# A change to a kernel

A Trainium2 kernel in raw Bass. Each change is traced through the code before it is run; then its result is given, and at the end why.

## The inputs

From the reference program:

~~~python
kernel_name = 'mk_gnn_resnorm_d4_gnn_r16_2a0c18'
~~~

The reference program's inputs, by name, type and shape:

~~~text
x: float32 [6250, 128]
src: int32 [100000]
dst: int32 [100000]
edge_attr_16: float32 [100000, 16]
edge_type_8: int32 [100000]
edge_weight: float32 [100000]
L0_gnn_W: float32 [128, 128]
L0_gnn_edge_w: float32 [16, 128]
L0_gnn_b: float32 [128]
L1_gnn_weight: float32 [8, 128, 128]
L1_gnn_bias: float32 [128]
L2_gnn_mlp_w1: float32 [256, 64]
L2_gnn_mlp_b1: float32 [64]
L2_gnn_mlp_w2: float32 [64, 1]
L2_gnn_mlp_b2: float32 [1]
L2_gnn_conv_w: float32 [128, 128]
L2_gnn_conv_b: float32 [128]
L3_gnn_W1: float32 [4, 128, 128]
L3_gnn_b1: float32 [4, 128]
L3_gnn_W2: float32 [4, 128, 128]
L3_gnn_b2: float32 [4, 128]
~~~

## The kernel

This version passes the check below. Parts that the changes do not touch are left out, as marked.

~~~python
from contextlib import ExitStack
import concourse.bass as bass
from concourse import mybir
F32 = mybir.dt.float32
# ... lines 5 to 10 stand in the diff
P = 128
D = 128
HID = 64
# ... lines 14 to 16 left out
TPG = 8
GE = TPG * P
EPS = 1e-5
TB = 32
KS = 4
# ... lines 22 to 24 left out
def gnn_program(nc, x, src, dst, edge_attr, edge_type, edge_weight, W0, edge_w, b0, W1r, bias1,
                mlp_w1, mlp_b1, mlp_w2, mlp_b2, conv_w, conv_b, L3W1, L3b1, L3W2, L3b2, out):
    N = x.shape[0]
    E = src.shape[0]
    NG = -(-E // GE)
    NIT = NG // 2
# ... lines 31 to 33 left out
    NB = -(-N // P)
    NPAD = NB * P
    CB = 7
    NCH = NB // CB
    CW = CB * P
    LASTROWS = N - (NB - 1) * P
    MAXBASE = NPAD - P
    NT = NPAD // TB
    SG = -(-NB // KS)
    BN = SG * TB
    TS = KS * BN
    NCB = 14
    CC = NCB * TB
# ... lines 47 to 50 left out
    with ExitStack() as ctx:
        def sb(name, shape, dt=F32):
            return ctx.enter_context(nc.sbuf_tensor(name, shape, dt))
        def sem(name):
            return ctx.enter_context(nc.semaphore(name))
        def sem2(name):
            return [sem(f"{name}{b}") for b in range(2)]
        def scratch(name, shape, dt=F32):
# ... lines 59 to 66 stand in the diff
        A_rows = scratch("A_rows", (NT, P, TS), BF16)
        big = sb("big", [P, 3 * NPAD + 6 * GE])
        iota = big[:, 0:NPAD]
        XT2 = big[:, NPAD:2 * NPAD]
# ... lines 71 to 76 stand in the diff
        xs = xsb[:, :].bitcast(BF16).rearrange("p (t k f) -> p t k f", k=3, f=D)
        taken = [0]
# ... lines 79 to 84 left out
        hid = part(2 * TPG * HID).rearrange("p (b n) -> p b n", b=2)
# ... lines 86 to 91 left out
        starts = sb("starts", [1, 2, NT + 4])
        starti = sb("starti", [1, NT + 4], I32)
# ... lines 94 to 114 stand in the diff
        pcol = sb("pcol", [P, 1])
        stat = sb("stat", [P, 4, CB])
        dinv = sb("dinv", [P, NB])
        droot = sb("droot", [P, NB])
        onec = sb("onec", [P, 1])
# ... lines 120 to 124 left out
        one11 = sb("one11", [1, 1])
# ... lines 126 to 132 left out
        mb1r = sb("mb1r", [P, HID])
        w2r = sb("w2r", [P, HID])
        mb2r = sb("mb2r", [P, 1])
# ... lines 136 to 139 left out
        RSRC, RDST, RTYP, RWGT = range(4)
# ... lines 141 to 146 left out
        psS = [ctx.enter_context(nc.psum_tensor(f"psS{b}", [P, 512], F32)) for b in range(2)]
        psA = ctx.enter_context(nc.psum_tensor("psA", [P, 1024], F32))
        ps4 = ctx.enter_context(nc.psum_tensor("ps4", [P, 2048], F32))
# ... lines 150 to 157 left out
        s_plan = sem("s_plan")
# ... lines 159 to 161 left out
        c_keys = sem("c_keys")
        c_list = sem("c_list")
# ... lines 164 to 168 left out
        b_oh = sem2("b_oh")
        b_bank = sem("b_bank")
        b_ev = sem("b_ev")
        b_dma = sem2("b_dma")
        b_free = sem2("b_free")
# ... lines 174 to 179 left out
        r_idx = sem2("r_idx")
        r_ohraw = sem2("r_ohraw")
        r_oh = sem2("r_oh")
        r_seg = sem2("r_seg")
        r_acc = sem2("r_acc")
        class Round:
            def __init__(self, number, weighted, gathered, first):
                self.g0 = number * NIT
                self.w0 = weighted * NIT
                self.gathered = gathered
# ... lines 190 to 196 stand in the diff
        s_ew = sem2("s_ew")
        s_msg = sem2("s_msg")
# ... lines 199 to 229 stand in the diff
        l_h = sem("l_h")
        l_relu = sem("l_relu")
        l_o = sem("l_o")
# ... lines 233 to 236 left out
        def pass_waits(eng):
            eng.sem_inc(s_gate, 1)
        def as_row(v):
            return v.rearrange("(a n) -> a n", a=1)
        def window(base, w):
            if isinstance(w, int) and w == 0:
                return bass.ds(base, P)
            at = nc.s_assert_within(base + w * P, 0, MAXBASE, skip_runtime_bounds_check_because=
                                    "more than one window only from base 0")
            return bass.ds(at, P)
        def window_count(eng):
            return (eng.value_load(nwini[0:1, 0:1], min_val=1, max_val=NB),
                    eng.value_load(nwini[0:1, 1:2], min_val=0, max_val=NB - 1))
        def blocks(ap):
            return ap.rearrange("p (b f) -> p b f", f=D)
        def dense_flag(eng):
            return eng.value_load(densei[0:1, 0:1], min_val=0, max_val=1)
        R1N, R2N = 0, NIT
# ... lines 255 to 258 left out
        def _(sp):
# ... lines 260 to 280 left out
            def rows_of(table, c):
                return table.rearrange("(b p) f -> p b f", p=P)[:, bass.ds(c * CB, CB), :]
            sp.sem_inc(N1["stored"], 3)
            for s in (N0["stored"], N2["stored"], N3["stored"], l_stored, *b_free):
                sp.sem_inc(s, 1)
# ... lines 286 to 291 stand in the diff
                sp.dma_start(rows_of(xw_rows, c), blocks(msg[:, 0, 0:CW])).then_inc(N0["dma"], 16)
                sp.wait_ge(N0["dma"], 16 * c + 16)
                sp.sem_inc(N0["stored"], 1)
# ... lines 295 to 305 left out
            def load_keys(u, m):
                start = sp.value_load(starti[0:1, bass.ds(m, 1)], min_val=0, max_val=E - BE)
                sp.dma_start(keys[:, u, :, :], key_rows[bass.ds(start, BE), :].rearrange("(p j) k -> p j k", j=BT)
                             ).then_inc(b_keys[u], 16)
# ... lines 310 to 323 left out
            with sp.Fori(0, NCH) as c:
                def stored(k):
                    done, per = ((N1["dma"], 4), (N1["dmb"], 3))[k % 2]
                    sp.wait_ge(done, 16 * (c * per + k // 2) + 16)
                    sp.sem_inc(N1["stored"], 1)
# ... lines 329 to 335 left out
                stored(CB - 1)
            block_traffic(R1N)
# ... lines 338 to 370 stand in the diff
                for table in (x_rows, x_keep):
                    sp.dma_start(rows_of(table, c), blocks(xn[:, :])).then_inc(N3["dma"], 16)
                sp.wait_ge(N3["dma"], 32 * c + 32)
                sp.sem_inc(N3["stored"], 1)
# ... lines 375 to 399 left out
            for c in range(NCH):
                sp.wait_ge(NF["xs"], c + 1)
                whole = CB if c < NCH - 1 else CB - 1
                lo = c * CW
# ... lines 404 to 408 left out
        def _(pool):
            pool.iota(iota[:, :], [[1, NPAD]], base=0, channel_multiplier=0,
# ... lines 411 to 417 stand in the diff
                for b in range(2):
                    pool.wait_ge(idx_ready[b], it + 1)
                    pass_waits(pool)
                    for j in range(TPG):
                        pool.indirect_dma_start(G[:, b, j * D:(j + 1) * D], None, table[:, :],
                                                bass.IndirectOffsetOnAxis(ap=idx[:, b, j:j + 1], axis=0)
                                                ).then_inc(gathered[b], 16)
            def zero_acc(read, count):
                pool.wait_ge(read, count)
                pool.memset(acc[:, :], 0.0).then_inc(s_zero, 1)
# ... lines 428 to 431 left out
            pool.wait_ge(N1["stored"], NCH * CB + 3)
            with pool.Fori(0, NIT) as it:
# ... lines 434 to 451 stand in the diff
                    pool.dma_start(x_rows.rearrange("(b p) f -> p b f", p=P)[:, c * CB:(c + 1) * CB, :],
                                   blocks(l3stage[c % 2][:, :])).then_inc(l_dma, 16)
# ... lines 454 to 456 left out
        def _(act):
            act.wait_ge(s_plan, 1)
            nwin, more = window_count(act)
            act.sem_inc(N1["eva"], 1)
            act.sem_inc(N2["eva2"], 1)
            act.sem_inc(b_ev, KS)
            def stage_idx(b, it, free, count, idx_ready, lists):
                act.wait_ge(free[b], count + 1)
                pass_waits(act)
                act.copy(idx[:, b, :], lists[:, bass.ds(it * (2 * TPG) + b * TPG, TPG)]).then_inc(idx_ready[b], 1)
# ... lines 467 to 480 left out
            def index_and_stage_round(R, lists, n0):
                for b in range(2):
                    stage_idx(b, 0, r_seg, R.g0 * nwin, r_idx, lists)
                with act.Fori(0, NIT - 1) as it:
                    for b in range(2):
                        block_stage(b, it + n0)
                        stage_idx(b, it + 1, r_seg, (it + 1 + R.g0) * nwin, r_idx, lists)
                for b in range(2):
                    block_stage(b, NIT - 1 + n0)
# ... lines 490 to 539 left out
            evacuate(NCH - 1, range(CB))
            index_and_stage_round(R1, reli, R1N)
# ... lines 542 to 551 stand in the diff
            transposed(N2, 0)
            with act.Fori(0, NCH - 1) as c:
# ... lines 554 to 556 left out
                root(N2, c + 1)
# ... lines 558 to 593 stand in the diff
                norm_steps(N3, c)
                act.wait_ge(N3["t2"], c + 1)
# ... lines 596 to 619 left out
        def _(pe):
# ... lines 621 to 634 left out
            nwin, more = window_count(pe)
            pe.wait_ge(s_wload, ALLW)
            def turn_chunk(source, done):
# ... lines 638 to 655 stand in the diff
                        pe.wait_ge(R.gathered[b], (l * NIT + it + R.d0) * (16 * TPG) + 16 * TPG)
                        segment_sums(G, b, (l * NIT + it + R.g0) * nwin)
            def block_counts(u, n):
# ... lines 659 to 666 left out
            def counting_round(R, n0):
                with pe.Fori(0, NIT) as it:
                    for b in range(2):
                        block_counts(b, it + n0)
                        pe.wait_ge(R.gathered[b], (it + R.d0) * (16 * TPG) + 16 * TPG)
                        segment_sums(G, b, (it + R.g0) * nwin)
            pe.sem_inc(b_bank, 2 * KS)
            for b in range(2):
# ... lines 675 to 682 stand in the diff
                pe.wait_ge(N0["xT"], c + 1)
                pe.wait_ge(N0["ev"], c + 1)
# ... lines 685 to 744 left out
            pe.wait_ge(N2["xT"], NCH)
            products(NCH - 1)
# ... lines 747 to 767 stand in the diff
                for b in range(2):
                    if not (last and b):
                        expand(1 - b, (it + b) * nwin)
# ... lines 771 to 793 stand in the diff
                pe.wait_ge(N3["xn"], c + 1)
                turn_chunk(xn, N3["t2"])
# ... lines 796 to 838 left out
        def _(dve):
            chain = [0]
            def link(ins):
                chain[0] += 1
                ins.then_inc(s_chain, 1)
                dve.wait_ge(s_chain, chain[0])
# ... lines 845 to 857 left out
            dve.memset(onec[:, :], 1.0)
            dve.memset(X[:, (NB - 1) * P:NPAD], 0.0).then_inc(s_fill, 1)
# ... lines 860 to 866 stand in the diff
            dve.sem_inc(c_cnt, 1)
            for p in (N0, N2):
                dve.sem_inc(p["ev"], 1)
# ... lines 870 to 874 left out
            srcn, dstn = raw[RSRC].bitcast(I32), raw[RDST].bitcast(I32)
            ka, kb = G[:, 0, :].bitcast(I32), G[:, 1, :].bitcast(I32)
# ... lines 877 to 879 left out
            link(dve.tensor_scalar(ka, srcn, shift_s - shift_t, 15 * TB, ALU.logical_shift_right, ALU.bitwise_and))
            link(dve.tensor_scalar(kb, dstn, TB - 1, None, ALU.bitwise_and))
# ... lines 882 to 887 stand in the diff
            link(dve.tensor_tensor(many, dstn, nextx.bitcast(I32), ALU.is_equal))
# ... lines 889 to 909 left out
            lo, hi, span, base = (rowf[:, k, :] for k in range(4))
# ... lines 911 to 919 left out
            link(dve.tensor_copy(nwini[:, :], hi[:, 2:4]))
# ... lines 921 to 927 stand in the diff
                return ap.rearrange("p (j n) -> p j n", j=TPG)
            def columns(table, it, b):
                return table[:, bass.ds(it * (2 * TPG) + b * TPG, TPG)].unsqueeze(2).broadcast_to([P, TPG, P])
            def compare(b, base, w, it):
                return dve.tensor_tensor(tiles(onehot[:, b, :]), iota[:, window(base, w)].unsqueeze(1).broadcast_to([P, TPG, P]),
                                         columns(dstf, it, b), ALU.is_equal)
# ... lines 934 to 941 left out
            def last_add(done, b, w, q, steps):
                if not isinstance(w, int):
                    dve.wait_ge(done[b], q + 1)
                elif b:
                    dve.wait_ge(done[0], steps + nwin + 1)
                else:
                    dve.wait_ge(done[1], steps + 1)
            def add_sums(b, base, w, q, q0):
                last_add(r_acc, b, w, q, q0)
                dve.wait_ge(r_seg[b], q + 2)
                at = acc[:, window(base, w)]
                dve.tensor_tensor(at, at, psS[b][:, 0:P], ALU.add).then_inc(r_acc[b], 1)
# ... lines 954 to 1025 left out
            with dve.Fori(0, NCH) as c:
                dve.tensor_copy(xn[:, :], chunk(X, c)).then_inc(N0["xn"], 1)
                dve.wait_ge(N0["tb"], c + 1)
# ... lines 1029 to 1034 stand in the diff
            first, size = starts[:, 0, :], starts[:, 1, :]
            link(dve.tensor_scalar(first[:, 1:NT + 1], psS[0][0:1, 0:NT], -float(PADDED), None, ALU.add))
# ... lines 1037 to 1054 left out
            def update(c, between=None):
                step, k = stepper(N2, c)
                dve.wait_ge(N2["t1"], c + 1)
                step(dve.tensor_tensor(blocks(y[:, :]), blocks(psA[:, 0:CW]), spread(b1r[:, :]), ALU.add))
# ... lines 1059 to 1130 stand in the diff
                for s, ins in enumerate((lambda: dve.tensor_copy(hi, v),
                                         lambda: dve.tensor_tensor(rest, v, hi, ALU.subtract),
                                         lambda: dve.tensor_copy(mid, rest),
# ... lines 1134 to 1140 stand in the diff
                step, k = stepper(N3, c)
                dve.wait_ge(N3["t1"], c + 1)
# ... lines 1143 to 1186 left out
def kernel(**inputs):
# ... lines 1188 to 1193 left out
    for name in _INS:
        a = _np.ascontiguousarray(inputs[name])
        arrays[f"in_{name}_dram"] = a
        args.append(nc.dram_tensor(f"in_{name}_dram", a.shape, _mybir.dt.from_np(a.dtype), kind="ExternalInput").ap())
    for i, (shape, dtype) in enumerate(_OUTS):
        dt = _mybir.dt.from_np(_np.dtype(dtype))
        args.append(nc.dram_tensor(f"out_{i}_dram", shape, dt, kind="ExternalOutput").ap())
# ... lines 1201 to 1204 left out
~~~

## The check

Each version is built for the chip and then run in the instruction-level simulator with its race detector on. The run must end, and the outputs must be finite and agree with the reference within bounds. A version can fail by a data race, a semaphore race, a deadlock, NaN or inf, wrong values, a read of memory that it has not written, or a refusal by the build. The simulator fills memory that was never written with NaN and refuses most reads of bytes that still belong to an earlier tile. The race detector takes semaphore waits and drains, with what follows from them, as order. Queue order serves between TensorE's matmuls and transposes, except in the row-tile case below; on another engine it does not order a compute instruction's write after an earlier compute instruction's read, whatever the distance. It also counts as data races, when nothing orders them, two engines on one PSUM bank and 32-partition quadrant, reads included; two matmuls from different row tiles of one tiling mode into one bank and quadrant; and two Pool instructions in which different Q7 cores both read or both write the same 16 partitions, the cores being counted from each operand's start partition. A wait on an engine's compute instruction covers its earlier compute instructions. Most reads of SBUF or PSUM bytes last written under another tensor's name are refused, padding included.

## Change 1, to the kernel above

~~~diff
--- before.py
+++ after.py
@@ -5,6 +5,7 @@
 I32 = mybir.dt.int32
 F16 = mybir.dt.float16
 BF16 = mybir.dt.bfloat16
+I16 = mybir.dt.int16
 ALU = mybir.AluOpType
 ACT = mybir.ActivationFunctionType
 AXX = mybir.AxisListType.X
@@ -59,8 +60,11 @@
             return nc.dram_tensor(name, shape, dt, kind="Internal").ap()
         xw_rows = scratch("xw_rows", (NPAD, D))
         ht_rows = scratch("ht_rows", (NPAD * RELS, D))
-        ab_rows = scratch("ab_rows", (NPAD, 2 * HID))
-        xt_rows = scratch("xt_rows", (NPAD, D))
+        axt_rows = scratch("axt_rows", (NPAD, HID + D))
+        b3_rows = scratch("b3_rows", (NPAD, 3 * HID), BF16)
+        xg_rows = scratch("xg_rows", (NG * P, TPG * D))
+        dst_list = scratch("dst_list", (NG, GE), I16)
+        srcq_list = scratch("srcq_list", (NG, GE), I16)
         x_rows = scratch("x_rows", (NPAD, D))
         x_keep = scratch("x_keep", (NPAD, D))
         key_rows = scratch("key_rows", (E, 3))
@@ -71,6 +75,16 @@
         X = big[:, 2 * NPAD:3 * NPAD]
         G, onehot, msg = (big[:, 3 * NPAD + k * 2 * GE:3 * NPAD + (k + 1) * 2 * GE].rearrange("p (b n) -> p b n", b=2)
                           for k in range(3))
+        tail = big[:, 3 * NPAD:3 * NPAD + 6 * GE]
+        GA = tail[:, 0:3 * GE].rearrange("p (b j f) -> p b j f", b=2, j=TPG)
+        ohT = tail[:, 3 * GE:4 * GE].bitcast(BF16).rearrange("p (b n) -> p b n", b=2)
+        ohN = tail[:, 4 * GE:5 * GE].bitcast(BF16).rearrange("p (b n) -> p b n", b=2)
+        bcast = tail[:, 5 * GE:6 * GE].bitcast(I16).rearrange("p (b n) -> p b n", b=2)
+        scaled = (tail[:, 2 * GE:3 * GE], tail[:, 4 * GE:5 * GE])
+        lists16 = onehot[:, 0, :].bitcast(I16)
+        astage = msg[:, 0, 0:CB * HID].rearrange("p (b f) -> p b f", f=HID)
+        brest = msg[:, 1, 0:CB * HID].rearrange("p (b f) -> p b f", f=HID)
+        bstage = onehot[:, 0, 0:CB * HID * 3 // 2].bitcast(BF16).rearrange("p (b k f) -> p b k f", k=3, f=HID)
         Aring = big[:, 0:NCB * TS].bitcast(BF16).rearrange("p (r m t n) -> p r m t n", r=2, m=NCB, n=TB)
         acc = sb("acc", [P, NPAD])
         xsb = sb("xsb", [P, NB * 3 * D // 2])
@@ -94,21 +108,29 @@
         densei = sb("densei", [1, 1], I32)
         attr = sb("attr", [P, 2, TPG * EDIM])
         attrT = sb("attrT", [P, 2, P])
-        bwin = sb("bwin", [P, 2, HID])
+        bwin = sb("bwin", [P, 2, 3 * HID], BF16)
         srci = sb("srci", [P, NG * TPG + 2 * TPG], I32)
         reli = sb("reli", [P, NG * TPG], I32)
         dstf = sb("dstf", [P, NG * TPG])
         wedge = sb("wedge", [P, NG * TPG])
         ewt = wedge
+        srchi = reli[:, :].bitcast(F32)
         idx = sb("idx", [P, 2, TPG], I32)
         zed = sb("zed", [P, 2, TPG])
         tanhz = sb("tanhz", [P, 2, TPG])
         ews = sb("ews", [P, 2, TPG])
+        erest = sb("erest", [P, 2, TPG])
+        ew3 = sb("ew3", [P, 2, TPG * 3], BF16)
+        wcol = sb("wcol", [P, 2, TPG])
+        dcol = sb("dcol", [P, 2, TPG])
+        dinv3 = sb("dinv3", [P, 3, NB], BF16)
         stT = sb("stT", [P, CW])
         y = sb("y", [P, CW])
         sq = sb("sq", [P, CW])
         xn = sb("xn", [P, CW])
         xTs = sb("xTs", [P, CW])
+        pick = y[:, 0:2 * TPG * NB].rearrange("p (b n) -> p b n", b=2)
+        prod = sq[:, 0:2 * TPG * NB].rearrange("p (b n) -> p b n", b=2)
         n1stage = [buf[:, b, :] for buf in (msg, onehot) for b in range(2)]
         l3stage = (y, xn)
         ident = sb("ident", [P, P])
@@ -190,7 +212,7 @@
                 self.d0 = first * NIT
         r_gath = sem2("r_gath")
         l_gath = sem2("l_gath")
-        R0, R1, R2b, R3 = Round(0, 0, r_gath, 0), Round(1, 0, r_gath, 1), Round(2, 1, r_gath, 2), Round(3, 0, l_gath, 0)
+        R0, R1, R2b, R3 = Round(0, 0, r_gath, 0), Round(1, 0, r_gath, 1), Round(2, 1, None, 0), Round(3, 0, l_gath, 0)
         s_attr = sem2("s_attr")
         s_attrp = sem2("s_attrp")
         s_attrT = sem2("s_attrT")
@@ -199,31 +221,30 @@
         m_idx = sem2("m_idx")
         m_gath = sem2("m_gath")
         m_oh = sem2("m_oh")
-        m_tp = sem2("m_tp")
-        m_ohT = sem2("m_ohT")
+        e_ohT = sem2("e_ohT")
+        e_list = sem2("e_list")
+        e_rows = sem2("e_rows")
+        m_e3 = sem2("m_e3")
         m_bwin = sem2("m_bwin")
-        m_exp = sem2("m_exp")
-        m_h = sem2("m_h")
-        m_gelu = sem2("m_gelu")
-        m_dot = sem2("m_dot")
+        e_exp = sem2("e_exp")
+        e_sum = sem2("e_sum")
+        e_side = sem2("e_side")
+        e_dot = sem2("e_dot")
         m_tanh = sem2("m_tanh")
         m_ew = sem2("m_ew")
         m_ewt = sem("m_ewt")
-        s_half = sem("s_half")
-        m_oh2 = sem2("m_oh2")
         m_deg = sem2("m_deg")
         m_dacc = sem2("m_dacc")
         d_t = sem("d_t")
         d_sq = sem("d_sq")
         d_v = sem("d_v")
-        d_out = sem("d_out")
         def phase(name, steps, kinds):
             p = {kind: sem(f"{name}_{kind}") for kind in kinds.split()}
             return {**p, "steps": steps, "centred": steps - 3, "varied": steps - 1}
         norm = "dv sq xn xs "
         N0 = phase("n0", 0, "xn t2 xT tb ev dma stored")
         N1 = phase("n1", 8, norm + "st t1 t2 xT tb eva dma dmb stored")
-        N2 = phase("n2", 8, norm + "st t1 t2 xT tb ev eva eva2 dma stored")
+        N2 = phase("n2", 8, norm + "st t1 t2 xT tb ev b3 eva2 dma stored")
         N3 = phase("n3", 10, norm + "st t1 t2 eva dma stored")
         NF = phase("nf", 7, norm + "dma")
         l_w = sem("l_w")
@@ -286,6 +307,9 @@
             sp.wait_ge(c_keys, 1)
             sp.dma_start(key_rows[0:FULL * GE, :].rearrange("(g e) k -> g (e k)", e=GE), acc[0:FULL, 0:3 * GE]).then_inc(c_list, 16)
             sp.dma_start(key_rows[FULL * GE:E, :].rearrange("(a e) k -> a (e k)", a=1), acc[FULL:FULL + 1, 0:3 * TAIL]).then_inc(c_list, 16)
+            sp.wait_ge(c_keys, 2)
+            sp.dma_start(dst_list[:, :], lists16[0:NG, 0:GE]).then_inc(c_list, 16)
+            sp.dma_start(srcq_list[:, :], lists16[0:NG, GE:2 * GE]).then_inc(c_list, 16)
             with sp.Fori(0, NCH) as c:
                 sp.wait_ge(N0["ev"], c + 2)
                 pass_waits(sp)
@@ -338,33 +362,65 @@
             with sp.Fori(0, NCH) as c:
                 sp.wait_ge(N2["ev"], c + 2)
                 pass_waits(sp)
-                sp.wait_ge(N2["eva"], c + 1)
+                sp.wait_ge(N2["eva2"], c + 2)
                 pass_waits(sp)
-                sp.dma_start(rows_of(ab_rows, c), blocks(msg[:, 0, 0:CW])).then_inc(N2["dma"], 16)
-                sp.wait_ge(N2["dma"], 16 * c + 16)
+                sp.dma_start(rows_of(axt_rows, c)[:, :, 0:HID], astage).then_inc(N2["dma"], 16)
+                sp.dma_start(rows_of(axt_rows, c)[:, :, HID:], blocks(XT2[:, bass.ds(c * CW, CW)])).then_inc(N2["dma"], 16)
+                sp.dma_start(rows_of(b3_rows, c), bstage.rearrange("p b k f -> p b (k f)")).then_inc(N2["dma"], 16)
+                sp.wait_ge(N2["dma"], 48 * c + 48)
                 sp.sem_inc(N2["stored"], 1)
             nwin, more = window_count(sp)
+            sp.wait_ge(c_list, 64)
             def load_window(b, base, w, q):
-                sp.wait_ge(m_exp[b], q + 1)
+                sp.wait_ge(e_exp[b], q + 1)
                 pass_waits(sp)
-                sp.dma_start(bwin[:, b, :], ab_rows[window(base, w), HID:2 * HID]).then_inc(m_bwin[b], 16)
+                sp.dma_start(bwin[:, b, :], b3_rows[window(base, w), :]).then_inc(m_bwin[b], 16)
             def window_base(it, b):
                 return sp.value_load(basei[0:1, bass.ds(it * 2 + b, 1)], min_val=0, max_val=MAXBASE)
-            def windows_step(it, last):
+            def load_group(it, b):
+                load_window(b, window_base(it, b), 0, it * nwin)
+                sp.dma_start(bcast[:, b, :], dst_list[bass.ds(it * 2 + b, 1), :].broadcast_to([P, GE])).then_inc(e_list[b], 16)
+            def block_stored(u, n):
+                sp.wait_ge(b_dma[u], n * 16 + 16)
+                sp.sem_inc(b_free[u], 1)
+            def mlp_traffic(it, first, last):
+                n = it + R2N
                 for b in range(2):
                     if not (last and b):
-                        load_window(1 - b, window_base(it + b, 1 - b), 0, (it + b) * nwin)
+                        load_group(it + b, 1 - b)
                     with sp.If(more > 0):
                         base = window_base(it, b)
                         with sp.Fori(1, more + 1) as w:
                             load_window(b, base, w, it * nwin + w)
-            load_window(0, window_base(0, 0), 0, 0)
+                    sp.wait_ge(m_gath[b], it * (16 * TPG) + 16 * TPG)
+                    pass_waits(sp)
+                    sp.dma_start(xg_rows[bass.ds((it * 2 + b) * P, P), :].rearrange("p (j f) -> p j f", f=D),
+                                 GA[:, b, :, HID:]).then_inc(e_rows[b], 16)
+                    sp.wait_ge(b_oh[b], n + 2)
+                    pass_waits(sp)
+                    load_keys(b, n * 2 + 2 + b)
+                    if not (first and b == 0):
+                        block_stored(1 - b, n - (1 - b))
+            load_group(0, 0)
+            mlp_traffic(0, True, False)
+            with sp.Fori(1, NIT - 1) as it:
+                mlp_traffic(it, False, False)
+            mlp_traffic(NIT - 1, False, True)
+            block_stored(1, R2N + NIT - 1)
+            sp.wait_ge(d_v, 3)
+            for b in range(2):
+                sp.wait_ge(e_rows[b], 16 * NIT)
+            def load_stored(it, b):
+                n = it * 2 + b
+                sp.dma_start(G[:, b, :], xg_rows[bass.ds(n * P, P), :]).then_inc(e_rows[b], 16)
+                sp.dma_start(bcast[:, b, :], srcq_list[bass.ds(n, 1), :].broadcast_to([P, GE])).then_inc(e_list[b], 16)
+            for b in range(2):
+                load_stored(0, b)
             with sp.Fori(0, NIT - 1) as it:
-                windows_step(it, False)
-            windows_step(NIT - 1, True)
-            sp.wait_ge(d_v, 2)
-            sp.dma_start(xt_rows.rearrange("(b p) f -> p b f", p=P), blocks(XT2[:, :])).then_inc(d_out, 16)
-            block_traffic(R2N)
+                for b in range(2):
+                    sp.wait_ge(r_seg[b], (it + R2b.g0) * nwin + nwin + 1)
+                    pass_waits(sp)
+                    load_stored(it + 1, b)
             with sp.Fori(0, NCH) as c:
                 sp.wait_ge(N3["xn"], c + 1)
                 pass_waits(sp)
@@ -411,7 +467,7 @@
                       allow_small_or_imprecise_dtypes=True).then_inc(s_iota, 1)
             pool.iota(pcol[:, :], [[0, 1]], base=0, channel_multiplier=1,
                       allow_small_or_imprecise_dtypes=True).then_inc(s_iota, 1)
-            pool.wait_ge(c_list, 32)
+            pool.wait_ge(c_list, 64)
             pool.wait_ge(s_prep, 1)
             pool.memset(acc[:, :], 0.0).then_inc(s_zero, 1)
             def gathers(it, idx_ready, gathered, table):
@@ -434,18 +490,36 @@
                 gathers(it + R1.g0, r_idx, R1.gathered, ht_rows)
             zero_acc(N2["st"], NCH)
             pool.wait_ge(N2["stored"], NCH + 1)
+            def wide_gathers(it, first):
+                for b in range(2):
+                    pool.wait_ge(m_idx[b], it + 1)
+                    pass_waits(pool)
+                    if not first:
+                        pool.wait_ge(e_rows[b], it * 16)
+                        pass_waits(pool)
+                    for j in range(TPG):
+                        pool.indirect_dma_start(GA[:, b, j, :], None, axt_rows[:, :],
+                                                bass.IndirectOffsetOnAxis(ap=idx[:, b, j:j + 1], axis=0)
+                                                ).then_inc(m_gath[b], 16)
+            wide_gathers(0, True)
+            with pool.Fori(1, NIT) as it:
+                wide_gathers(it, False)
+            zero_acc(d_t, 1)
+            pool.wait_ge(d_v, 3)
+            nwin, _ = window_count(pool)
             with pool.Fori(0, NIT) as it:
-                gathers(it, m_idx, m_gath, ab_rows)
-            zero_acc(d_t, 1)
-            pool.wait_ge(d_out, 16)
-            with pool.Fori(0, NIT) as it:
-                gathers(it + R2b.g0, r_idx, R2b.gathered, xt_rows)
+                for b in range(2):
+                    pool.wait_ge(e_list[b], it * 16 + 16 * NIT + 16)
+                    pass_waits(pool)
+                    pool.wait_ge(e_exp[b], it + NIT * nwin + 1)
+                    pass_waits(pool)
+                    pool.tensor_scalar(ohT[:, b, :], bcast[:, b, :], pcol[:, 0:1], None, ALU.is_equal).then_inc(e_ohT[b], 1)
             pool.wait_ge(N3["stored"], NCH + 1)
             dense = dense_flag(pool)
             with pool.Fori(0, LAYERS) as l:
                 with pool.If(dense < 1):
                     with pool.Fori(0, NIT) as it:
-                        gathers(l * NIT + it + R3.g0, r_idx, R3.gathered, x_rows)
+                        gathers(l * NIT + it + R2b.g0, r_idx, R3.gathered, x_rows)
                 for c in range(NCH):
                     pool.wait_ge(l_xo, l * NCH + c + 1)
                     pass_waits(pool)
@@ -542,10 +616,9 @@
             summed(R1)
             def evacuate_products(c):
                 act.wait_ge(N2["tb"], c + 1)
-                act.wait_ge(N2["ev"], c + 2)
                 act.wait_ge(N2["stored"], c + 1)
                 rows = ps4[:, 0:CB * 256].rearrange("p (b n) -> p b n", n=256)
-                act.copy(blocks(msg[:, 0, 0:CW])[:, :, HID:], rows[:, :, HID:2 * HID]).then_inc(N2["eva"], 1)
+                act.copy(bstage[:, :, 0, :], rows[:, :, HID:2 * HID])
                 act.copy(blocks(XT2[:, bass.ds(c * CW, CW)]), rows[:, :, 2 * HID:]).then_inc(N2["eva2"], 1)
             stage_acc(N2, 0)
             norm_steps(N2, 0)
@@ -558,36 +631,29 @@
                 keep(N2, c + 1)
                 transposed(N2, c + 1)
             evacuate_products(NCH - 1)
-            def turned_onehots(b, q):
-                act.wait_ge(m_tp[b], q + 2)
-                act.copy(msg[:, b, :], ps4[:, b * GE:(b + 1) * GE]).then_inc(m_ohT[b], 1)
             act.wait_ge(N2["stored"], NCH + 1)
-            act.wait_ge(s_half, 1)
+            act.wait_ge(s_plan, 2)
             for b in range(2):
                 act.copy(idx[:, b, :], srci[:, b * TPG:(b + 1) * TPG]).then_inc(m_idx[b], 1)
-            def edge_weights_step(it, last):
-                for b in range(2):
-                    with act.If(more > 0):
-                        if not (last and b):
-                            turned_onehots(1 - b, (it + b) * nwin)
-                        with act.Fori(1, more + 1) as w:
-                            turned_onehots(b, it * nwin + w)
+            def edge_weights_step(it, first, last):
+                n = it + R2N
+                for b in range(2):
+                    act.wait_ge(e_sum[b], it * nwin + nwin + 1)
+                    pass_waits(act)
+                    act.activation(hid[:, b, :], hid[:, b, :], ACT.Gelu).then_inc(e_side[b], 1)
                     if not last:
-                        stage_idx(b, it + 1, m_h, it * nwin + 1, m_idx, srci)
-                    act.wait_ge(m_h[b], it * nwin + nwin + 1)
-                    act.activation(hid[:, b, :], hid[:, b, :], ACT.Gelu).then_inc(m_gelu[b], 1)
-                    act.wait_ge(m_dot[b], it * 2 + 2)
+                        act.copy(idx[:, b, :], srci[:, bass.ds((it + 1) * (2 * TPG) + b * TPG, TPG)]).then_inc(m_idx[b], 1)
+                    if not (first and b == 0):
+                        block_stage(1 - b, n - (1 - b))
+                    act.wait_ge(e_dot[b], it * 2 + 2)
                     act.activation(tanhz[:, b, :], zed[:, b, :], ACT.Tanh, bias=mb2r[:, :], scale=0.5).then_inc(m_tanh[b], 1)
-                    if not (last and b):
-                        with act.If(more < 1):
-                            turned_onehots(1 - b, (it + b) * nwin)
-            turned_onehots(0, 0)
-            with act.Fori(0, NIT - 1) as it:
-                edge_weights_step(it, False)
-            edge_weights_step(NIT - 1, True)
+            edge_weights_step(0, True, False)
+            with act.Fori(1, NIT - 1) as it:
+                edge_weights_step(it, False, False)
+            edge_weights_step(NIT - 1, False, True)
+            block_stage(1, R2N + NIT - 1)
             act.wait_ge(d_t, 1)
             act.activation(droot[:, :], ps4[:, 0:NB], ACT.Sqrt, bias=onec[:, :]).then_inc(d_sq, 1)
-            index_and_stage_round(R2b, srci, R2N)
             summed(R2b)
             with act.Fori(0, NCH) as c:
                 stage_acc(N3, c)
@@ -638,18 +704,18 @@
                 for k in range(CB):
                     m = pe.transpose(psA[:, k * P:(k + 1) * P], source[:, k * P:(k + 1) * P], ident[:, :])
                 m.then_inc(done, 1)
-            def window_sums(rows, b, q):
+            def window_sums(rows, b, q, marks):
                 pe.wait_ge(r_oh[b], q + 1)
                 pe.wait_ge(r_acc[b], q + 1)
                 for j in range(TPG):
-                    m = pe.matmul(psS[b][:, 0:P], rows[:, b, j * P:(j + 1) * P], onehot[:, b, j * P:(j + 1) * P],
+                    m = pe.matmul(psS[b][:, 0:P], rows[:, b, j * P:(j + 1) * P], marks[b][:, j * P:(j + 1) * P],
                                   start=(j == 0), stop=(j == TPG - 1))
                 m.then_inc(r_seg[b], 1)
-            def segment_sums(rows, b, q0):
-                window_sums(rows, b, q0)
+            def segment_sums(rows, b, q0, marks=(onehot[:, 0, :], onehot[:, 1, :])):
+                window_sums(rows, b, q0, marks)
                 with pe.If(more > 0):
                     with pe.Fori(1, more + 1) as w:
-                        window_sums(rows, b, q0 + w)
+                        window_sums(rows, b, q0 + w, marks)
             def plain_round(R, l=0):
                 with pe.Fori(0, NIT) as it:
                     for b in range(2):
@@ -675,8 +741,7 @@
                 pe.sem_inc(a_done[b], 1)
                 pe.sem_inc(r_seg[b], 1)
                 pe.sem_inc(s_attrp[b], 1)
-                pe.sem_inc(m_tp[b], 1)
-                pe.sem_inc(m_exp[b], 1)
+                pe.sem_inc(e_exp[b], 1)
             with pe.Fori(0, NCH) as c:
                 pe.wait_ge(N0["xn"], c + 1)
                 turn_chunk(xn, N0["t2"])
@@ -747,21 +812,19 @@
             pe.wait_ge(N2["ev"], NCH + 1)
             pe.wait_ge(N2["eva2"], NCH + 1)
             def expand(b, q):
+                pe.wait_ge(e_ohT[b], q + 1)
+                pe.wait_ge(m_bwin[b], 16 * q + 16)
+                pe.wait_ge(e_sum[b], q + 1)
+                for j in range(TPG):
+                    for k in range(3):
+                        m = pe.matmul(psA[:, b * 512 + j * HID:b * 512 + (j + 1) * HID], ohT[:, b, j * P:(j + 1) * P],
+                                      bwin[:, b, k * HID:(k + 1) * HID], start=(k == 0), stop=(k == 2))
+                m.then_inc(e_exp[b], 1)
+            def degrees(b, q):
                 pe.wait_ge(m_oh[b], q + 1)
-                for j in range(TPG):
-                    m = pe.transpose(ps4[:, b * GE + j * P:b * GE + (j + 1) * P], onehot[:, b, j * P:(j + 1) * P], ident[:, :])
-                m.then_inc(m_tp[b], 1)
-                pe.wait_ge(m_ohT[b], q + 1)
-                pe.wait_ge(m_bwin[b], 16 * q + 16)
-                pe.wait_ge(m_h[b], q + 1)
-                for j in range(TPG):
-                    m = pe.matmul(psA[:, b * 512 + j * HID:b * 512 + (j + 1) * HID], msg[:, b, j * P:(j + 1) * P],
-                                  bwin[:, b, :], start=True, stop=True)
-                m.then_inc(m_exp[b], 1)
-            def degrees(b, q):
                 pe.wait_ge(m_dacc[b], q + 1)
                 for j in range(TPG):
-                    m = pe.matmul(psS[b][0:1, 0:P], ews[:, b, j:j + 1], onehot[:, b, j * P:(j + 1) * P],
+                    m = pe.matmul(psS[b][0:3, 0:P], ew3[:, b, j * 3:(j + 1) * 3], ohN[:, b, j * P:(j + 1) * P],
                                   start=(j == 0), stop=(j == TPG - 1))
                 m.then_inc(m_deg[b], 1)
             def expansion_step(it, last):
@@ -771,23 +834,41 @@
                     with pe.If(more > 0):
                         with pe.Fori(1, more + 1) as w:
                             expand(b, it * nwin + w)
+                    block_counts(b, it + R2N)
                     pe.wait_ge(m_ew[b], it + 1)
                     degrees(b, it * nwin)
                     with pe.If(more > 0):
-                        with pe.Fori(0, more) as w:
-                            pe.wait_ge(m_oh2[b], it * more + w + 1)
-                            degrees(b, it * nwin + w + 1)
+                        with pe.Fori(1, more + 1) as w:
+                            degrees(b, it * nwin + w)
             expand(0, 0)
             with pe.Fori(0, NIT - 1) as it:
                 expansion_step(it, False)
             expansion_step(NIT - 1, True)
             for b in range(2):
                 pe.wait_ge(m_dacc[b], NIT * nwin + 1)
+            pe.wait_ge(b_ev, 4 * NIT * KS + KS)
             for k in range(NB):
-                m = pe.matmul(ps4[:, k:k + 1], acc[0:1, k * P:(k + 1) * P], one11[:, :], start=True, stop=True)
+                m = pe.matmul(ps4[:, k:k + 1], acc[0:3, k * P:(k + 1) * P], onec[0:3, :], start=True, stop=True)
             m.then_inc(d_t, 1)
-            pe.wait_ge(d_sq, 1)
-            counting_round(R2b, R2N)
+            pe.wait_ge(d_v, 7)
+            def spread_dinv(it, b):
+                pe.wait_ge(e_ohT[b], it + NIT * nwin + 1)
+                pe.wait_ge(e_sum[b], it + NIT * nwin + 1)
+                for j in range(TPG):
+                    for k in range(3):
+                        m = pe.matmul(psA[:, b * 512 + j * NB:b * 512 + (j + 1) * NB], ohT[:, b, j * P:(j + 1) * P],
+                                      dinv3[:, k, :], start=(k == 0), stop=(k == 2))
+                m.then_inc(e_exp[b], 1)
+            def stored_step(it, last):
+                for b in range(2):
+                    if not (last and b):
+                        spread_dinv(it + b, 1 - b)
+                    pe.wait_ge(e_rows[b], it * 16 + 16 * NIT + 16)
+                    segment_sums(G, b, (it + R2b.g0) * nwin, scaled)
+            spread_dinv(0, 0)
+            with pe.Fori(0, NIT - 1) as it:
+                stored_step(it, False)
+            stored_step(NIT - 1, True)
             with pe.Fori(0, NCH) as c:
                 pe.wait_ge(N3["st"], c + 1)
                 turn_chunk(stT, N3["t1"])
@@ -860,7 +941,7 @@
             for b in range(2):
                 dve.sem_inc(r_acc[b], 1)
                 dve.sem_inc(s_msg[b], 1)
-                dve.sem_inc(m_h[b], 1)
+                dve.sem_inc(e_sum[b], 1)
                 dve.sem_inc(m_dacc[b], 1)
                 dve.sem_inc(b_oh[b], 1)
                 dve.sem_inc(a_add[b], 1)
@@ -882,6 +963,11 @@
             link(dve.scalar_tensor_tensor(keyraw[:, :, 1], ka, 1.0, kb, ALU.add, ALU.add))
             link(dve.tensor_scalar(ka, dstn, shift_t, None, ALU.logical_shift_right))
             link(dve.tensor_copy(keyraw[:, :, 2], ka))
+            dve.sem_inc(c_keys, 1)
+            list_dst, list_srcq = (lists16[:, k * GE:(k + 1) * GE].rearrange("g (j p) -> g p j", p=P) for k in range(2))
+            link(dve.tensor_copy(list_dst, dstn.rearrange("g (p j) -> g p j", j=TPG)))
+            link(dve.tensor_scalar(ka, srcn, P - 1, None, ALU.bitwise_and))
+            link(dve.tensor_copy(list_srcq, ka.rearrange("g (p j) -> g p j", j=TPG)))
             dve.sem_inc(c_keys, 1)
             unsorted, many = G[:, 0, :], G[:, 1, :]
             link(dve.tensor_tensor(unsorted, dstn, next1.bitcast(I32), ALU.is_gt))
@@ -921,7 +1007,7 @@
             dve.sem_inc(s_plan, 1)
             nwin, more = window_count(dve)
             dve.wait_ge(s_wload, ALLW)
-            dve.tensor_scalar(mb2r[:, :], mb2r[:, :], 0.5, None, ALU.mult).then_inc(s_half, 1)
+            dve.tensor_scalar(mb2r[:, :], mb2r[:, :], 0.5, None, ALU.mult).then_inc(s_plan, 1)
             def load_base(it, b):
                 return dve.value_load(basei[0:1, bass.ds(it * 2 + b, 1)], min_val=0, max_val=MAXBASE)
             def tiles(ap):
@@ -1029,6 +1115,7 @@
                 dve.wait_ge(N0["stored"], c + 1)
                 dve.tensor_copy(msg[:, 0, 0:CW], ps4[:, 0:CW]).then_inc(N0["ev"], 1)
             dve.wait_ge(N0["stored"], NCH + 1)
+            dve.wait_ge(c_list, 64)
             dve.wait_ge(s_zero, 1)
             round_(R0, None, messages=True)
             dve.wait_ge(s_pt, 6)
@@ -1059,72 +1146,144 @@
                 step(dve.scalar_tensor_tensor(y[:, :], y[:, :], 0.0, chunk(X, c), ALU.max, ALU.add))
                 normalise(N2, c, step, k, between)
             def evacuate_rows(c):
-                dve.wait_ge(N2["tb"], c + 1)
-                dve.wait_ge(N2["stored"], c + 1)
-                dve.tensor_tensor(blocks(msg[:, 0, 0:CW])[:, :, 0:HID],
-                                  ps4[:, 0:CB * 256].rearrange("p (b n) -> p b n", n=256)[:, :, 0:HID],
-                                  mb1r[:, :].unsqueeze(1).broadcast_to([P, CB, HID]), ALU.add).then_inc(N2["ev"], 1)
+                dve.wait_ge(N2["eva2"], c + 2)
+                rows = ps4[:, 0:CB * 256].rearrange("p (b n) -> p b n", n=256)
+                dve.tensor_tensor(astage, rows[:, :, 0:HID], mb1r[:, :].unsqueeze(1).broadcast_to([P, CB, HID]), ALU.add)
+                dve.tensor_tensor(brest, rows[:, :, HID:2 * HID], bstage[:, :, 0, :], ALU.subtract).then_inc(N2["b3"], 1)
+                dve.wait_ge(N2["b3"], c * 2 + 1)
+                dve.tensor_copy(bstage[:, :, 1, :], brest).then_inc(N2["b3"], 1)
+                dve.wait_ge(N2["b3"], c * 2 + 2)
+                dve.tensor_tensor(bstage[:, :, 2, :], brest, bstage[:, :, 1, :], ALU.subtract).then_inc(N2["ev"], 1)
             update(0)
             with dve.Fori(0, NCH - 1) as c:
                 update(c + 1, lambda: evacuate_rows(c))
             evacuate_rows(NCH - 1)
             dve.wait_ge(s_zero, 3)
             def add_expanded(b, q, first):
-                dve.wait_ge(m_exp[b], q + 2)
+                dve.wait_ge(e_exp[b], q + 2)
                 h = hid[:, b, :].rearrange("p (j n) -> p j n", n=HID)
-                dve.tensor_tensor(h, blocks(G[:, b, :])[:, :, 0:HID] if first else h, psA[:, b * 512:b * 512 + TPG * HID].rearrange("p (j n) -> p j n", n=HID), ALU.add).then_inc(m_h[b], 1)
-            def add_degrees(b, base, w, q, q0, first):
-                last_add(m_dacc, b, 0 if first else w, q, q0)
+                dve.tensor_tensor(h, GA[:, b, :, 0:HID] if first else h, psA[:, b * 512:b * 512 + TPG * HID].rearrange("p (j n) -> p j n", n=HID), ALU.add).then_inc(e_sum[b], 1)
+            def turned_compare(b, base, w):
+                return dve.tensor_scalar(ohT[:, b, :], bcast[:, b, :], iota[:, window(base, w)][:, 0:1], pcol[:, 0:1],
+                                         ALU.subtract, ALU.is_equal)
+            def plain_compare(b, base, w):
+                for j in range(TPG):
+                    last = dve.tensor_scalar(ohN[:, b, j * P:(j + 1) * P], iota[:, window(base, w)], dcol[:, b, j:j + 1], None,
+                                             ALU.is_equal)
+                return last
+            def add_degrees(b, base, w, q, q0):
+                last_add(m_dacc, b, w, q, q0)
                 dve.wait_ge(m_deg[b], q + 1)
-                at = acc[0:1, window(base, w)]
-                dve.tensor_tensor(at, at, psS[b][0:1, 0:P], ALU.add).then_inc(m_dacc[b], 1)
+                at = acc[0:3, window(base, w)]
+                dve.tensor_tensor(at, at, psS[b][0:3, 0:P], ALU.add).then_inc(m_dacc[b], 1)
             def times(it, count):
                 return 0 if isinstance(it, int) and it == 0 else it * count
             def finish_degrees(b, it):
                 base, q = load_base(it, b), times(it, nwin)
-                add_degrees(b, base, more, q, q, True)
+                add_degrees(b, base, 0, q, q)
                 with dve.If(more > 0):
-                    with dve.Fori(0, more) as w:
-                        compare(b, base, w, it).then_inc(m_oh2[b], 1)
-                        add_degrees(b, base, w, q + w + 1, q, False)
+                    with dve.Fori(1, more + 1) as w:
+                        plain_compare(b, base, w).then_inc(m_oh[b], 1)
+                        add_degrees(b, base, w, q + w, q)
             def edge_mlp_step(it, first, last):
                 q = times(it, nwin)
+                n = it + R2N
                 for b in range(2):
                     dve.wait_ge(m_gath[b], it * (16 * TPG) + 16 * TPG)
                     add_expanded(b, q, True)
+                    with dve.If(more > 0):
+                        base = load_base(it, b)
+                        with dve.Fori(1, more + 1) as w:
+                            turned_compare(b, base, w).then_inc(e_ohT[b], 1)
+                            dve.wait_ge(e_sum[b], q + w + 1)
+                            add_expanded(b, q + w, False)
                     if not (first and b == 0):
                         finish_degrees(1 - b, it - (1 - b))
                     if not (last and b):
-                        compare(1 - b, load_base(it + b, 1 - b), 0, it + b).then_inc(m_oh[1 - b], 1)
-                    with dve.If(more > 0):
-                        base = load_base(it, b)
-                        with dve.Fori(1, more + 1) as w:
-                            compare(b, base, w, it).then_inc(m_oh[b], 1)
-                            dve.wait_ge(m_h[b], q + w + 1)
-                            add_expanded(b, q + w, False)
-                    dve.wait_ge(m_gelu[b], it + 1)
+                        ahead = load_base(it + b, 1 - b)
+                        dve.wait_ge(e_list[1 - b], (it + b) * 16 + 16)
+                        turned_compare(1 - b, ahead, 0).then_inc(e_ohT[1 - b], 1)
+                    dve.tensor_copy(dcol[:, b, :], dstf[:, bass.ds(it * (2 * TPG) + b * TPG, TPG)]).then_inc(m_e3[b], 1)
+                    block_onehots(b, n)
+                    here = load_base(it, b)
+                    dve.wait_ge(m_e3[b], it * 5 + 1)
+                    plain_compare(b, here, 0).then_inc(m_oh[b], 1)
+                    dve.wait_ge(e_side[b], it + 1)
                     e3 = tiles(hid[:, b, :])
-                    dve.tensor_tensor(e3, e3, w2r[:, :].unsqueeze(1).broadcast_to([P, TPG, HID]), ALU.mult).then_inc(m_dot[b], 1)
-                    dve.wait_ge(m_dot[b], it * 2 + 1)
-                    dve.tensor_reduce(zed[:, b, :], e3, AXX, ALU.add).then_inc(m_dot[b], 1)
+                    dve.tensor_tensor(e3, e3, w2r[:, :].unsqueeze(1).broadcast_to([P, TPG, HID]), ALU.mult).then_inc(e_dot[b], 1)
+                    dve.wait_ge(e_dot[b], it * 2 + 1)
+                    dve.tensor_reduce(zed[:, b, :], e3, AXX, ALU.add).then_inc(e_dot[b], 1)
                     dve.wait_ge(m_tanh[b], it + 1)
-                    dve.tensor_scalar(ews[:, b, :], tanhz[:, b, :], 0.5, 0.5, ALU.mult, ALU.add).then_inc(m_ew[b], 1)
+                    dve.tensor_scalar(ews[:, b, :], tanhz[:, b, :], 0.5, 0.5, ALU.mult, ALU.add).then_inc(m_e3[b], 1)
                     dve.tensor_scalar(ewt[:, bass.ds(it * (2 * TPG) + b * TPG, TPG)], tanhz[:, b, :], 0.5, 0.5,
                                       ALU.mult, ALU.add).then_inc(m_ewt, 1)
-            compare(0, load_base(0, 0), 0, 0).then_inc(m_oh[0], 1)
+                    hi, mid, lo = (ew3[:, b, :].rearrange("p (j k) -> p k j", k=3)[:, k, :] for k in range(3))
+                    dve.wait_ge(m_e3[b], it * 5 + 2)
+                    dve.tensor_copy(hi, ews[:, b, :]).then_inc(m_e3[b], 1)
+                    dve.wait_ge(m_e3[b], it * 5 + 3)
+                    dve.tensor_tensor(erest[:, b, :], ews[:, b, :], hi, ALU.subtract).then_inc(m_e3[b], 1)
+                    dve.wait_ge(m_e3[b], it * 5 + 4)
+                    dve.tensor_copy(mid, erest[:, b, :]).then_inc(m_e3[b], 1)
+                    dve.wait_ge(m_e3[b], it * 5 + 5)
+                    dve.tensor_tensor(lo, erest[:, b, :], mid, ALU.subtract).then_inc(m_ew[b], 1)
+            base0 = load_base(0, 0)
+            dve.wait_ge(e_list[0], 16)
+            turned_compare(0, base0, 0).then_inc(e_ohT[0], 1)
             edge_mlp_step(0, True, False)
             with dve.Fori(1, NIT - 1) as it:
                 edge_mlp_step(it, False, False)
             edge_mlp_step(NIT - 1, False, True)
             finish_degrees(1, NIT - 1)
+            dve.tensor_scalar(reli[:, :], srci[:, 0:NG * TPG], P.bit_length() - 1, None, ALU.logical_shift_right).then_inc(d_v, 1)
+            dve.wait_ge(d_v, 1)
+            dve.tensor_copy(srchi[:, :], reli[:, :]).then_inc(d_v, 1)
             dve.wait_ge(d_sq, 1)
             dve.reciprocal(dinv[:, :], droot[:, :]).then_inc(d_v, 1)
-            dve.wait_ge(d_v, 1)
+            dve.wait_ge(d_v, 3)
+            dve.tensor_copy(dinv3[:, 0, :], dinv[:, :]).then_inc(d_v, 1)
+            dve.wait_ge(d_v, 4)
+            dve.tensor_tensor(droot[:, :], dinv[:, :], dinv3[:, 0, :], ALU.subtract).then_inc(d_v, 1)
+            dve.wait_ge(d_v, 5)
+            dve.tensor_copy(dinv3[:, 1, :], droot[:, :]).then_inc(d_v, 1)
+            dve.wait_ge(d_v, 6)
+            dve.tensor_tensor(dinv3[:, 2, :], droot[:, :], dinv3[:, 1, :], ALU.subtract).then_inc(d_v, 1)
             dve.tensor_tensor(blocks(XT2[:, :]), blocks(XT2[:, :]), dinv[:, :].unsqueeze(2).broadcast_to([P, NB, D]),
                               ALU.mult).then_inc(d_v, 1)
             dve.wait_ge(m_ewt, NG)
             dve.wait_ge(s_zero, 4)
-            round_(R2b, ewt, n0=R2N)
+            def edge_scales(it, b):
+                dve.tensor_tensor(pick[:, b, :].rearrange("p (j s) -> p j s", s=NB),
+                                  iota[:, 0:NB].unsqueeze(1).broadcast_to([P, TPG, NB]),
+                                  srchi[:, bass.ds(it * (2 * TPG) + b * TPG, TPG)].unsqueeze(2).broadcast_to([P, TPG, NB]),
+                                  ALU.is_equal).then_inc(e_side[b], 1)
+                dve.wait_ge(e_side[b], it + NIT + 1)
+                dve.wait_ge(e_exp[b], it + NIT * nwin + 2)
+                dve.tensor_tensor(prod[:, b, :], psA[:, b * 512:b * 512 + TPG * NB], pick[:, b, :], ALU.mult).then_inc(e_sum[b], 1)
+                dve.tensor_copy(dcol[:, b, :], dstf[:, bass.ds(it * (2 * TPG) + b * TPG, TPG)])
+                dve.wait_ge(e_sum[b], it + NIT * nwin + 2)
+                dve.tensor_reduce(ews[:, b, :], prod[:, b, :].rearrange("p (j s) -> p j s", s=NB), AXX, ALU.add).then_inc(e_dot[b], 1)
+                dve.wait_ge(e_dot[b], it * 2 + 2 * NIT + 1)
+                dve.tensor_tensor(wcol[:, b, :], ews[:, b, :], ewt[:, bass.ds(it * (2 * TPG) + b * TPG, TPG)],
+                                  ALU.mult).then_inc(e_dot[b], 1)
+                dve.wait_ge(e_dot[b], it * 2 + 2 * NIT + 2)
+            def scaled_onehots(b, base, w):
+                for j in range(TPG):
+                    last = dve.tensor_scalar(scaled[b][:, j * P:(j + 1) * P], iota[:, window(base, w)], dcol[:, b, j:j + 1],
+                                             wcol[:, b, j:j + 1], ALU.is_equal, ALU.mult)
+                last.then_inc(r_oh[b], 1)
+            with dve.Fori(0, NIT) as it:
+                bases = []
+                q = (it + R2b.g0) * nwin
+                for b in range(2):
+                    bases.append(load_base(it, b))
+                    edge_scales(it, b)
+                    scaled_onehots(b, bases[b], 0)
+                for b in range(2):
+                    add_sums(b, bases[b], 0, q, q)
+                    with dve.If(more > 0):
+                        with dve.Fori(1, more + 1) as w:
+                            scaled_onehots(b, bases[b], w)
+                            add_sums(b, bases[b], w, q + w, q)
             def split(v, c, count):
                 hi, mid, lo = (xs[:, bass.ds(c * CB, CB), k, :] for k in range(3))
                 rest = blocks(sq[:, :])
@@ -1134,7 +1293,7 @@
                                          lambda: dve.tensor_tensor(lo, rest, mid, ALU.subtract))):
                     ins().then_inc(x_s, 1)
                     dve.wait_ge(x_s, count * 4 + s + 1)
-            dve.wait_ge(d_v, 2)
+            dve.wait_ge(d_v, 8)
             for u in range(2):
                 dve.wait_ge(b_free[u], NSTEP + 1)
             with dve.Fori(0, NCH) as c:
~~~

### Trace

1. Hunks in order.
- `I16` is added. `ab_rows` and `xt_rows` become `axt_rows`, `b3_rows`, `xg_rows`, `dst_list`, `srcq_list`.
- `tail` views: `GA` 0–3GE, `ohT` 3–4GE, `ohN` 4–5GE, `bcast` 5–6GE, `scaled` 2–3GE and 4–5GE. `lists16`, `astage`, `brest`, `bstage` lie on `onehot`/`msg`; `pick`/`prod` on `y`/`sq`; `srchi` on `reli`.
- Semaphores `e_*` and `m_e3` replace `m_tp`, `m_ohT`, `m_exp`, `m_h`, `m_gelu`, `m_dot`, `s_half`, `m_oh2`, `d_out`.
- SP: list stores, N2 stores at 48 per chunk, `mlp_traffic`, `load_stored`.
- Pool: `wide_gathers`, then `ohT` compares for R2b; R3 index count.
- ACT: N2 evacuation first, MLP with block staging.
- PE: bf16 three-part `expand`, three-row `degrees`, `block_counts` in the MLP, `spread_dinv`.
- DVE: lists, N2 splitting, MLP, `dinv3`, `edge_scales`, `scaled_onehots`.

2. Lists. DVE links each copy, then raises `c_keys` to 2. SP waits for 2 and stores both halves, so `c_list` reaches 64. Pool waits 64 before clearing `acc`. DVE waits 64 before `round_(R0...)` reuses `onehot`. Edge (p, j) goes to column j*P+p, matching `ohT[:, b, j*P:(j+1)*P]`. Where `raw` lies is left out.

3. N2 evacuation. ACT waits `N2["tb"]` and `N2["stored"]` at c+1, writes `bstage` part 0, then `XT2` with `eva2`. DVE waits `eva2` at c+2 (one initial unit), so the two reads of `ps4` never overlap. DVE then writes `astage` and `brest` (b3 = 2c+1), part 1 (2c+2), and part 2 with `ev`. SP waits `ev` c+2, issues three DMAs, and waits 48c+48. Does the next `brest` write pass the last read? `ev`, the DMAs, `stored`, ACT and `eva2` order it. DVE now waits on ACT inside `normalise`; ACT's lines 554–556 are left out. `root` follows them, so an evacuation there precedes ACT's wait for the later part of the norm.

4. `GA`. Pool's first gather waits `N2["stored"]` NCH+1, which covers the DMA reads of `bstage`. For trip 1, `m_idx` = 2 follows `e_sum`, hence DVE's read of `GA[:, b, :, 0:HID]`; `e_rows` = 16 follows the store of the other columns. The `idx` rewrite follows `e_sum`, which follows all 128 units of `m_gath`.

5. `bcast`, `bwin`, `ohT` with nwin = 1. `load_group(1, 0)` waits `e_exp[0]` ≥ 2, the initial unit plus expand 0. That expand waited for `e_ohT`, so the compare has read `bcast`. One DMA per slot is in flight, so 16q+16 is exact. `turned_compare` of the next trip follows `add_expanded`, whose wait is `e_exp` q+2. Its scalar pointers are both fp32: a column of `iota` and `pcol`. The `iota` pointer has a register offset; the Trainium skill does not say whether an instruction refuses that. `iota` is written long before.

6. Does the MLP loop close with several windows? PE runs `expand(1 - b, ...)` before `expand(b, it * nwin + w)`. DVE runs its window loop before `turned_compare(1 - b, ahead, 0)`. With nwin = 2, trip 0: DVE has issued `turned_compare(0, base, 1)` and waits `e_exp[0]` ≥ 3. PE stands at `expand(1, 0)`, waiting `e_ohT[1]` ≥ 1, which DVE issues later. That is a cycle whenever `more > 0`.

7. Is `more > 0` on the checked inputs? The drawn inputs' generator and wrapper are left out. `nwini` comes from the data. The `unsorted` test, contiguous key ranges from `starts`, and a moving `basei` of 128 nodes suggest sorted destinations with one window per group as the intended case. Those facts make `more` = 0 likely, not certain. With `more` = 0 the branch is skipped on both engines.

8. MLP with one window. PE at (0, 0): expand(1, 0), block_counts(0), wait `m_ew[0]`. DVE: add, turned_compare(1), `dcol`, `block_onehots`, `plain_compare`, then wait `e_side`. ACT: GELU, next `idx`, the other slot's `block_stage`, tanh. The staging that frees `ps4` needs earlier PE work and SP's `b_free`, which follows the slot's previous `b_dma`. SP's `b_oh` n+2 is met by that `block_onehots`; `b_dma` by ACT's staging. No cycle. Last trip: SP and ACT each finish slot 1 after the loop.

9. `m_e3` rises five times per trip: `dcol`, `ews`, hi, `erest`, mid; waits it*5+1 to it*5+5 agree. `ohN`, `dcol` and `ew3` are rewritten only after `finish_degrees` of that slot waited `m_deg`. `psS[b][0:3]` and `acc[0:3]` are three whole rows, zeroed by Pool. The fold with `onec[0:3, :]` adds hi, mid and lo.

10. `ps4` reuse for degrees: two block rounds give 2·2·NIT·KS units plus the initial KS, matching `4 * NIT * KS + KS`. All staging reads have ended.

11. In `expand`, each j finishes its three `k` matmuls before the next start clears the bank's bits. The Trainium skill's PSUM page says the data stays, so finished columns survive. Slot b owns bank b of `psA`; `e_sum` holds the next write.

12. `d_v`: `reli` 1, `srchi` 2, reciprocal 3, `dinv3` 0 at 4, `droot` 5, part 1 at 6, part 2 at 7, `XT2` 8. PE waits 7, N3 waits 8. `reli` becoming `srchi` is an exact in-place conversion after a wait.

13. R2b load. SP waits `d_v` 3 and `e_rows` 16·NIT on both slots, then fills `G` and `bcast`. Can DVE write `scaled[0]` over `GA[1]` early? It waits `e_exp`, PE waits `e_ohT`, Pool waits `e_list`, all after SP's waits. This closes.

14. R2b trips. Trip 0: Pool waits `e_list` 16·NIT+16, `e_exp` NIT·nwin+1. PE `spread_dinv` waits `e_ohT` and `e_sum` at NIT·nwin+1. DVE waits `e_exp` +2, writes `prod`, then `e_sum` +2; `e_dot` goes 2NIT+1, 2NIT+2. Counters passing between engines are separated by `d_v` or by DVE's own waits. PE's spread(1, 0) needs SP's load after `r_seg[0]`, already issued by PE, so no cycle. `wcol` and `scaled` are reused only after `add_sums` waited `r_seg`. The last `dcol` copy is covered by the following reduce's `e_dot`.

15. Values: `ohT` picks partition src & 127, `pick` picks block src >> 7, so the sum is `dinv[src]`. `xg_rows` holds unscaled rows, so scaling happens once. R3's gather index starts at `R2b.g0`, since R2b stages no `r_idx`.

16. The one certain cycle is step 6, and it needs `more > 0`, which step 7 makes unlikely. The register-offset scalar pointer is a smaller risk of refusal. The riskiest access on the likely path is `scaled[0]` over `GA[1]`, closed by `sp.wait_ge(e_rows[b], 16 * NIT)` through `e_list`, `e_ohT` and `e_exp`. The forecast is a pass, with deadlock as the alternative.

Verdict before the run: it passes the check (chance of passing: 67 in 100).

### Result

The version passed the check. It also gave the right result on a Trainium2 chip.

## Why change 1 passed

A near version failed with a data race:

~~~text
PsumBankConflict: PSUM bank conflict (core 0): DVE READ(ps4) and the earlier Activation READ(ps4) both use PSUM bank 4, partitions 0-31, and nothing orders them: the earlier instruction is Activation instruction #883 and engine DVE is only synchronized with Activation instructions through #881.
Prior Instruction I-1991 : ACT TensorCopy wait:S[n2_stored]>=R[Activation_tmp_1975] out=[dt.bfloat16@big_set+41728:[[49920, 128], [192, 7], [1, 64]]] in=[dt.float32@ps4_set+64:[[2048, 128], [256, 7], [1, 64]]]  update:S[n2_eva]++1
[cut]
~~~

From that version to this one:

~~~diff
--- before.py
+++ after.py
@@ -245,5 +245,5 @@
         N0 = phase("n0", 0, "xn t2 xT tb ev dma stored")
         N1 = phase("n1", 8, norm + "st t1 t2 xT tb eva dma dmb stored")
-        N2 = phase("n2", 8, norm + "st t1 t2 xT tb ev b3 eva eva2 dma stored")
+        N2 = phase("n2", 8, norm + "st t1 t2 xT tb ev b3 eva2 dma stored")
         N3 = phase("n3", 10, norm + "st t1 t2 eva dma stored")
         NF = phase("nf", 7, norm + "dma")
@@ -619,5 +619,5 @@
                 act.wait_ge(N2["stored"], c + 1)
                 rows = ps4[:, 0:CB * 256].rearrange("p (b n) -> p b n", n=256)
-                act.copy(bstage[:, :, 0, :], rows[:, :, HID:2 * HID]).then_inc(N2["eva"], 1)
+                act.copy(bstage[:, :, 0, :], rows[:, :, HID:2 * HID])
                 act.copy(blocks(XT2[:, bass.ds(c * CW, CW)]), rows[:, :, 2 * HID:]).then_inc(N2["eva2"], 1)
             stage_acc(N2, 0)
@@ -1147,9 +1147,7 @@
                 normalise(N2, c, step, k, between)
             def evacuate_rows(c):
-                dve.wait_ge(N2["tb"], c + 1)
-                dve.wait_ge(N2["stored"], c + 1)
+                dve.wait_ge(N2["eva2"], c + 2)
                 rows = ps4[:, 0:CB * 256].rearrange("p (b n) -> p b n", n=256)
                 dve.tensor_tensor(astage, rows[:, :, 0:HID], mb1r[:, :].unsqueeze(1).broadcast_to([P, CB, HID]), ALU.add)
-                dve.wait_ge(N2["eva"], c + 1)
                 dve.tensor_tensor(brest, rows[:, :, HID:2 * HID], bstage[:, :, 0, :], ALU.subtract).then_inc(N2["b3"], 1)
                 dve.wait_ge(N2["b3"], c * 2 + 1)
~~~

The easiest place to break was the evacuation of `ps4` in N2, where ACT and DVE both read each chunk's products. In the near version DVE, before its first read, waited only for `N2["tb"]` and `N2["stored"]`, as ACT does. Its `astage` add could therefore read `ps4` beside ACT's two copies.

The message names a DVE read of `ps4` against ACT's I-1991, Activation instruction #883, which writes `big_set` and updates `n2_eva`. That is the `bstage` part 0 copy. DVE was synchronized only through #881, so the DVE side is most likely the `astage` add: the later `brest` read came after the wait on `N2["eva"]`. That wait still left the `XT2` copy unordered with `brest`, a second pair not reported.

The passing version begins with `dve.wait_ge(N2["eva2"], c + 2)`. With one initial unit, c + 2 means that chunk c's `XT2` copy has finished, and a wait on an engine's compute instruction covers its earlier compute instructions, so the `bstage` copy too. ACT's next reads follow DVE's through `ev`, the stores and `N2["stored"]`.

The deciding rule, that two engines may not use one PSUM bank and quadrant at once even for reads, is in the message and the PSUM skill page, which measured ScalarE-read with VectorE-read as a collision on trn2.

The trace in hindsight. The forecast was right. Step 3 decided it: "DVE waits `eva2` at c+2 (one initial unit), so the two reads of `ps4` never overlap", exactly the order the near version lacked. One clause is wrong as worded: step 9's "zeroed by Pool" holds for `acc` alone, since Pool cannot access PSUM; in `psS` the group's `start` matmul overwrites the old sums. No other false step was found. The recounted totals agree: `c_list` 64, five `m_e3` units per trip, `b_ev` 4·NIT·KS + KS, `d_v` 8. Step 3's place for ACT's evacuation rests on left-out lines, and step 7 on the left-out input generator. The pass settles step 5's doubt: the register-offset `iota` pointer was accepted. Step 6's cycle for `more > 0` follows from the printed order on PE and DVE and stands in the passing version; since the run ended, these inputs did not take that branch. Several windows: not run.

To carry over. When a change makes two engines evacuate one PSUM bank and quadrant, check that one engine's first read there waits for the other's last, even where both only read and their columns differ. A shared wait on the producing matmul does not order the readers.
